# A change to a kernel

A Trainium2 kernel in Tile. Each change is traced through the code before it is run; then its result is given, and at the end why.

## The inputs

From the reference program:

~~~python
kernel_name = 'mk_flamingo_gated_d4_seqx_r8_0dbdb7'
~~~

The reference program's inputs, by name, type and shape:

~~~text
x: float32 [2, 256, 256]
ctx_2048: float32 [2, 512, 256]
mask_BxS2_bk0: bool [2, 512]
g_xattn: float32 [4]
g_ffn: float32 [4]
L0_ffn_W_up: float32 [1024, 256]
L0_ffn_W_gate: float32 [1024, 256]
L0_ffn_W_down: float32 [256, 1024]
L1_xattn_Wq: float32 [256, 2048]
L1_xattn_Wk: float32 [256, 2048]
L1_xattn_Wv: float32 [256, 2048]
L1_xattn_Wo: float32 [2048, 256]
L1_ffn_w_gate_up: float32 [2048, 256]
L1_ffn_w_down: float32 [256, 1024]
L2_xattn_Wq: float32 [256, 256]
L2_xattn_Wg: float32 [256, 256]
L2_xattn_bg: float32 [256]
L2_xattn_Wkv: float32 [512, 256]
L2_xattn_Wo: float32 [256, 256]
L2_ffn_router_w: float32 [256, 8]
L2_ffn_gate_w: float32 [8, 256, 512]
L2_ffn_up_w: float32 [8, 256, 512]
L2_ffn_down_w: float32 [8, 512, 256]
L3_ffn_router: float32 [256, 8]
L3_ffn_w_up_gate: float32 [8, 256, 352]
L3_ffn_w_down: float32 [8, 176, 256]
L3_ffn_shared_w_up_gate: float32 [256, 1408]
L3_ffn_shared_w_down: float32 [704, 256]
~~~

## The kernel

This version passes the check below. Parts that the changes do not touch are left out, as marked.

~~~python
from collections import deque
from contextlib import ExitStack
from functools import partial
import concourse.bass as bass
import concourse.tile as tile
from concourse import mybir
from concourse.masks import make_identity
from concourse._compat import with_exitstack
F32 = mybir.dt.float32
F32R = mybir.dt.float32r
I32 = mybir.dt.int32
U8 = mybir.dt.uint8
AF = mybir.ActivationFunctionType
ALU = mybir.AluOpType
AX = mybir.AxisListType
P = 128
NT = 4
D = 256
T = NT * P
B = 2
M = 512
E = 8
# ... lines 23 to 28 left out
CAP = 160
J = 704
JCH = [(i * P, min(P, J - i * P)) for i in range(6)]
FCH = [(i * P, P) for i in range(8)]
# ... lines 33 to 35 left out
def flamingo(ctx: ExitStack, tc: tile.TileContext, a: dict, out: bass.AP):
    nc = tc.nc
    def pool(name, bufs, space=None):
# ... lines 39 to 41 left out
    q4 = pool("q4", Q4)
# ... lines 43 to 45 left out
    ps_acc = pool("ps_acc", 2, bass.MemoryType.PSUM)
    x = const.tile([P, NT, D], F32, name="x")
    ctx_nat = const.tile([P, B, 2, 2 * D], F32, name="ctx_nat")
    ctxT = const.tile([P, B, 2, M], F32, name="ctxT")
# ... lines 50 to 86 left out
    router3 = const.tile([P, 2, E], F32, name="router3")
    nc.sync.dma_start(router3, a["router3"].rearrange("(k p) e -> p k e", p=P))
# ... lines 89 to 96 left out
    before = const.tile([P, P], F32R, name="before")
# ... lines 98 to 112 left out
    for e in range(E):
        nc.gpsimd.memset(rev[:, :, e : e + 1], float(E - e))
    base3 = const.tile([P, NT, E], F32, name="base3")
    for e in range(E):
        last_const = nc.gpsimd.memset(base3[:, :, e : e + 1], float(CAP * e))
    dram = pool("slots", 1, bass.MemoryType.DRAM)
    xg = dram.tile([E * CAP, D], F32, name="xg")
    og = dram.tile([E * CAP, D], F32, name="og")
# ... lines 121 to 144 left out
    line, pool_line, pe_line = [], [], []
    def inline(i, line=line):
        if line:
            if line[-1] is not None:
                behind(i, line[-1], "in the order of the text")
            line[:] = [i]
        return i
    def norm_stats(n):
        st = small.tile([P, 6], F32, tag="st", name="st", bufs=4)
        mv = small.tile([P, 2], F32, tag="mv", name="mv", bufs=4)
        rstd = small.tile([P, 1], F32, tag="rstd", name="rstd", bufs=4)
        inline(nc.vector.bn_stats(st, x[:, n, :]))
        inline(nc.vector.bn_aggr(mv, st))
        inline(nc.gpsimd.tensor_tensor(rstd, mv[:, 1:2], eps_ln, ALU.add), pool_line)
        inline(nc.gpsimd.tensor_tensor(rstd, rstd, less_half, ALU.pow), pool_line)
        return mv[:, 0:1], rstd
    def norm_apply(n, xn, stats):
        inline(nc.vector.tensor_scalar(xn[:, n, :], x[:, n, :], *stats, ALU.subtract, ALU.mult))
    def norm_tiles(take, xn=None):
        ready = 0 if xn is None else NT
        if xn is None:
            xn = q4.tile([P, NT, D], F32, tag="q4", name="xn")
        for n in range(NT):
            if not ready:
                norm_apply(n, xn, norm_stats(n))
            tr = ps_tr.tile([P, 2, P], F32, tag="tr", name="tr")
            for k in range(2):
                inline(nc.tensor.transpose(tr[:, k, :], xn[:, n, k * P : (k + 1) * P], ident), pe_line)
            take(n, tr)
        return xn
    def tokens(t, n):
        return t[:, n // 2, :, n % 2 * P : (n % 2 + 1) * P]
    def batch(t, k, ts=slice(0, T)):
        return t[:, ts.start // 256 : ts.stop // 256, k, :]
    def normed_T(keep=False):
        xT = q4.tile([P, B, 2, 256], F32, tag="q4", name="xT")
        xn = norm_tiles(lambda n, tr: nc.scalar.copy(tokens(xT, n), tr))
        return (xn, xT) if keep else xT
    def by_batch(chunks, split=2):
        for b in range(B):
            for ci in range(split):
                yield ci, chunks[ci], slice(b * 256, (b + 1) * 256)
        for ci in range(split, len(chunks)):
            yield ci, chunks[ci], slice(0, T)
    def mm(shape=None):
        return ps_mm.tile(shape or [P, 512], F32, tag="mm", name="mm")
    def chain(dst, pairs):
        for i, (lhsT, rhs) in enumerate(pairs):
            inline(nc.tensor.matmul(dst, lhsT=lhsT, rhs=rhs, start=(i == 0), stop=(i == len(pairs) - 1)), pe_line)
    def add_to_x(n, acc, scalar, cols=slice(0, D)):
        return inline(nc.vector.scalar_tensor_tensor(x[:, n, cols], acc, scalar, x[:, n, cols], ALU.mult, ALU.add))
    def softmax_rows(scores, total):
        nmax = small.tile([P, 1], F32, tag="nmax", name="nmax")
        nc.vector.reduce_max(nmax, scores, axis=AX.X, negate=True)
        pr = q2.tile([P, M], F32, tag="q2", name="prob")
        nc.scalar.activation(pr, scores, AF.Exp, bias=nmax, accum_out=total)
        return pr
    silus = []
# ... lines 203 to 209 stand in the diff
                ps[ci] = mm(), mm()
            pa, pb = ps[ci]
            for w, p in ((act_w, pa), (lin_w, pb)):
                chain(p[:sz, ts], [(w(k, off, sz), batch(xT, k, ts)) for k in range(2)])
            if ts.stop == T:
# ... lines 215 to 220 stand in the diff
            chain(acc, [(hT[ci // 2][:sz, ci % 2, n * P : (n + 1) * P], w(ci, sz)) for ci, (_, sz) in enumerate(chunks)])
            add_to_x(n, acc, scalar(n))
    signs, scales, bounds, parts = [], [], [], []
    def ternary_sum(w):
        part = small.tile([P, 1], F32, tag="tq", name="tq_part")
        inline(nc.vector.tensor_reduce(part, w, AX.X, ALU.add, apply_absolute_value=True))
        parts.append(part)
    def ternary_scale(tot):
        i = nc.tensor.matmul(tot, lhsT=ones, rhs=parts[len(scales)], start=True, stop=True)
        sc = small.tile([P, 3], F32, tag="tq_sc", name="tq_sc", bufs=3)
        inline(nc.vector.tensor_scalar(sc[:, 0:1], tot, 1.0 / (1024 * D), 1e-8, ALU.mult, ALU.add))
        inline(nc.vector.tensor_scalar_mul(sc[:, 1:2], sc[:, 0:1], 0.5))
        inline(nc.vector.tensor_scalar_mul(sc[:, 2:3], sc[:, 0:1], -0.5))
        scales.append(sc[:, 0:1])
        bounds.append(sc)
        return i
    below = deque()
    def ternary_below(w):
        for i in range(2):
            wi, sc = l0_w[w][:, i * 1024 : (i + 1) * 1024], bounds[w]
            t = q4.tile([P, 1024], F32, tag="q4", name="tern")
            inline(nc.gpsimd.tensor_scalar(t, wi, sc[:, 2:3], None, ALU.is_lt), pool_line)
            below.append((wi, sc, t))
    def ternary_signs():
        for _ in range(2):
            wi, sc, t = below.popleft()
            signs.append(q4.tile([P, 1024], F32R, tag="q4", name="signs"))
            inline(nc.vector.scalar_tensor_tensor(signs[-1], wi, sc[:, 1:2], t, ALU.is_gt, ALU.subtract))
    def halves(hi, lo, v):
        top = q2.tile([P, T], F32, tag="q2", name="top")
# ... lines 251 to 257 left out
    xn = q4.tile([P, NT, D], F32, tag="q4", name="xn")
# ... lines 259 to 261 left out
    line.append(None)
# ... lines 263 to 268 left out
    for i in range(2):
        inline(nc.vector.reduce_sum(par[:, i : i + 1], same_head[:, i::2, 0], axis=AX.X))
# ... lines 271 to 280 left out
    def queries(tiles, stats):
        for n, st in zip(tiles, stats):
            norm_apply(n, xn, st)
            for i in range(2):
                inline(nc.vector.tensor_scalar(qm[:, n, i, :], xn[:, n, :], par[:, i : i + 1], 0.25, ALU.mult, ALU.mult))
# ... lines 286 to 289 left out
    for b in range(B):
# ... lines 291 to 301 left out
    def l0_scores(n, i, half):
        b, hf = n // 2, n % 2
        ps = [ps_l0.tile([P, 2, D], F32, tag="s0", name="s0") for _ in range(4)]
# ... lines 305 to 310 left out
        es = [q2.tile([P, 2, D], F32, tag="q2", name="e0") for _ in range(4)]
        for j in range(4):
            exps.append(nc.scalar.activation(es[j], ps[j], AF.Exp))
        return es
    def l0_values(n, i, half, es, acc):
        b, hf = n // 2, n % 2
        for k in range(2):
            c = 2 * half + k
            for j in range(4):
                in_turn(nc.tensor.matmul(acc[32 * j : 32 * j + 32, :], lhsT=vo[:, b, c, 4 * hf + j, i, :],
                                         rhs=es[j][:, k, :], start=(c == 0), stop=(c == 3)))
    def l0_join(i, acc, mixed):
        for m in range(2):
# ... lines 324 to 326 left out
            else:
                inline(nc.vector.scalar_tensor_tensor(mixed[:, m, :], acc, ours, mixed[:, m, :], ALU.mult, ALU.add))
    def l0_exchange(mixed, scale=False, end=False):
        p = ps_acc.tile([P, 2, D], F32, tag="acc", name="den") if end else ps_l0.tile([P, 2, D], F32, tag="s0", name="den")
# ... lines 331 to 341 left out
    xn0 = q4.tile([P, NT, D], F32, tag="q4", name="xn")
    mixed, acc, es, stats = {}, {}, {}, {}
    for s in range(18):
        n = s // 4
        if s < 16:
            es[s] = l0_scores(n, s // 2 % 2, s % 2)
        if 1 <= s <= 16:
            m, i, half = (s - 1) // 4, (s - 1) // 2 % 2, (s - 1) % 2
            if half == 0:
                acc[m, i] = ps_acc.tile([P, D], F32, tag="acc", name="acc")
            l0_values(m, i, half, es.pop(s - 1), acc[m, i])
# ... lines 353 to 361 left out
        if s % 4 == 2 and s < 16:
            mixed[n] = q2.tile([P, 2, D], F32, tag="q2", name="mixed")
            l0_join(0, acc[n, 0], mixed[n])
            if n == 0:
                queries([2, 3], [norm_stats(m) for m in (2, 3)])
            else:
                ternary_signs()
            if n:
                norm_apply(n - 1, xn0, stats[n - 1])
# ... lines 371 to 374 left out
        if s % 4 == 1 and s > 1:
            den = l0_exchange(mixed[n - 1], n == 2, n == 4)
            l0_finish(n - 1, den, mixed[n - 1])
            stats[n - 1] = norm_stats(n - 1)
            if n < 3:
                ternary_below(n)
    norm_apply(3, xn0, stats[3])
    line.clear()
    pool_line.clear()
    l0_psum.close()
    ps_mm = pool("ps_mm", 4, bass.MemoryType.PSUM)
    ps_tr = pool("ps_tr", 2, bass.MemoryType.PSUM)
    HD = 128
    def l1_values_of(g):
        v = slab[:, 8 + 2 * (g % 2) : 10 + 2 * (g % 2), :].rearrange("p s (m c) -> p (s m) c", m=4)
        for mt in range(8):
            p = mm()
# ... lines 392 to 395 left out
    def l1_keys_of(h):
        kT = q4.tile([P, B * M], F32, tag="q4", name="kT")
        for b in range(B):
            p = mm()
            chain(p, [(l1_w[h // 4][1][:, k, (h % 4) * HD : (h % 4 + 1) * HD], ctxT[:, b, k, :])
                      for k in range(2)])
            nc.scalar.copy(kT[:, b * M : (b + 1) * M], p)
        return kT
    v_next = l1_values_of(0)
    def transposed(pr, dst, view=None):
        tr = ps_tr.tile([P, 4, P], F32, tag="tr", name="tr")
        for c in range(4):
            inline(nc.tensor.transpose(tr[:, c, :], pr[:, c * P : (c + 1) * P] if view is None else view(pr, c), ident), pe_line)
        evict(dst, tr)
    def dense_ffn(layer, act, lin, dn):
        xT = normed_T()
        aw = act.rearrange("p (k e) -> p k e", k=2)
# ... lines 413 to 419 stand in the diff
        def split(n, tr):
            top = q1.tile([P, 2, P], F32, tag="q1", name="topx")
            nc.vector.tensor_scalar(top.bitcast(I32), tr.bitcast(I32), -4096, None, ALU.bitwise_and)
            nc.scalar.copy(tokens(xs[0], n), top)
            nc.vector.tensor_sub(tokens(xs[1], n), tr, top)
        norm_tiles(split, xn0)
        s2 = small.tile([P, 1], F32, tag="s2", name="s2", bufs=1)
        nc.vector.tensor_mul(s2, scales[1], scales[2])
        nc.vector.tensor_mul(s2, s2, gf(0))
        outs = [ps_acc.tile([P, T], F32, tag="acc", name="outT") for _ in range(2)]
        def l0_down(c, h):
            w = signs[4 + c // 4].rearrange("p (c d) -> p c d", d=D)[:, c % 4, :]
            for dh in range(2):
                for i in range(2):
                    nc.tensor.matmul(outs[dh], lhsT=w[:, dh * P : (dh + 1) * P], rhs=h[:, i, :],
                                     start=(c == 0 and i == 0), stop=(c == 7 and i == 1))
        ps = {}
        for c, _, ts in by_batch(FCH):
            if c not in ps:
                ps[c] = mm(), mm()
            for w, p in zip((0, 2), ps[c]):
                chain(p[:, ts], [(signs[w + k][:, c * P : (c + 1) * P], batch(h, k, ts)) for k in range(2) for h in xs])
            if ts.stop == T:
                s = q2.tile([P, T], F32, tag="q2", name="silu")
                nc.scalar.activation(s, ps[c][0], AF.Silu, scale=scales[0])
                nc.vector.tensor_mul(s, s, ps[c][1])
                h = q4.tile([P, 2, T], F32R, tag="q4", name="hT")
# ... lines 447 to 449 left out
        for dh in range(2):
            p = outs[dh]
            o = q2.tile([P, T], F32, tag="q2", name="o0")
# ... lines 453 to 457 left out
            nc.vector.scalar_tensor_tensor(cols, tr, s2, cols, ALU.mult, ALU.add)
# ... lines 459 to 461 left out
    xT = normed_T()
    def l1_scores(b, qT, kT):
        cols = slice(b * 256, (b + 1) * 256)
        es = []
        for half in range(2):
            s = mm([P, 2, D])
# ... lines 468 to 472 left out
            es.append(e)
        t = q2.tile([P, 2, D], F32, tag="q2", name="t1")
        nc.vector.tensor_add(t, es[0], es[1])
        nc.vector.tensor_add(t[:, 0, :], t[:, 0, :], t[:, 1, :])
        return es, t
    def l1_attend(b, hl, v, es, t, oT):
        acc = ps_acc.tile([P, 2, D], F32, tag="acc", name="acc")
        chain(acc[:, 0, :], [(v[:, b * 4 + c, hl * HD : (hl + 1) * HD], es[c // 2][:, c % 2, :]) for c in range(4)])
# ... lines 481 to 486 left out
    def l1_out(g, oTs):
        wo = l1_w[g][3]
        for n in range(NT):
            acc = ps_acc.tile([P, D], F32, tag="acc", name="acc")
# ... lines 491 to 497 left out
    for g in range(4):
        v, oTs = v_next, []
        for hl in range(4):
            h = 4 * g + hl
            kT = keys.popleft()
            qT = q2.tile([P, T], F32, tag="q2", name="qT")
            p = mm()
            chain(p, [(l1_w[g][0][:, k, hl * HD : (hl + 1) * HD], batch(xT, k)) for k in range(2)])
            nc.scalar.activation(qT, p, AF.Copy, scale=HD ** -0.5)
            oT = q2.tile([P, T], F32, tag="q2", name="oT")
            oTs.append(oT)
            for b in range(B):
                es, t = l1_scores(b, qT, kT)
                later(lambda b=b, hl=hl, v=v, es=es, t=t, oT=oT: l1_attend(b, hl, v, es, t, oT), 1)
# ... lines 512 to 521 left out
    iota = q4.tile([P, SL], F32, tag="q4", name="iota")
    iota_i = q4.tile([P, SL], I32, tag="q4", name="iota_i")
# ... lines 524 to 532 left out
    near1 = small.tile([P, E], F32, tag="near", name="near", bufs=1)
    far = small.tile([P, E], F32, tag="far", name="far", bufs=1)
    nc.vector.tensor_copy(near1, iota[:, 1:512:64])
    nc.vector.tensor_scalar(far, near1, -1.0, 449.0, ALU.mult, ALU.add)
# ... lines 537 to 545 left out
    nc.gpsimd.dma_start(xg.rearrange("(g p) d -> p g d", p=P), zero.unsqueeze(1).to_broadcast([P, E * CAP // P, D]))
# ... lines 547 to 553 left out
    k2 = [q4.tile([P, 4, D], F32, tag="q4", name="k2") for _ in range(B)]
    v2 = [q4.tile([P, 3, 2, P + 1], F32, tag="q4", name="v2") for _ in range(3)]
    for t in v2:
        nc.gpsimd.memset(t[:, :, :, P : P + 1], 1.0)
    kv = q2.tile([P, B, 2, P], F32, tag="q2", name="kv")
    ks = small.tile([P, B, 2, 8], F32, tag="ks2", name="ks2", bufs=1)
    for t in (line, pe_line):
# ... lines 561 to 566 left out
    def positives(dst, z, t):
        inline(nc.vector.scalar_tensor_tensor(dst, z, 0.0, t, ALU.max, ALU.add))
    def keys2(mt):
        p = mm()
# ... lines 571 to 576 left out
    def products2(w, b):
        p = mm([P, 2, 256])
# ... lines 579 to 581 left out
    gate2 = q4.tile([P, 2, T], F32, tag="q4", name="gate2")
# ... lines 583 to 587 left out
    def summary2(b):
        for dh in range(2):
            p = ps_acc.tile([P, D], F32, tag="acc", name="acc")
# ... lines 591 to 595 left out
            inline(nc.vector.scalar_tensor_tensor(kv[:, b, dh, :], p[:, 0:P], 0.5, same_flat, ALU.mult, ALU.mult))
    def sums2(b):
        den = ps_acc.tile([P, 2, 2, 8], F32, tag="acc", name="den2")
# ... lines 599 to 601 left out
        num = mm([P, 2, 256])
# ... lines 603 to 610 left out
    def gated2(b, num):
        for i in range(2):
            g = gate2[:, :, (2 * b + i) * P : (2 * b + i + 1) * P]
            inline(nc.vector.scalar_tensor_tensor(g, g, 1.0, num[:, :, i * P : (i + 1) * P], ALU.add, ALU.mult))
    def spread2(wide_r):
        rs = ps_tr.tile([P, 2, 2, P], F32, tag="tr", name="tr")
        for i in range(2):
            for dh in range(2):
                inline(nc.tensor.transpose(rs[:, i, dh, :], wide_r[:, i, dh * P : (dh + 1) * P], ident), pe_line)
# ... lines 620 to 624 left out
    def out2(n):
        acc = ps_acc.tile([P, D], F32, tag="acc", name="acc")
        chain(acc, [(gate2[:, dh, n * P : (n + 1) * P], woT2[:, dh, :]) for dh in range(2)])
        add_to_x(n, acc, gx(2))
    xn = q4.tile([P, NT, D], F32, tag="q4", name="xn")
    for n in range(NT - 1):
        norm_apply(n, xn, norm_stats(n))
    last = norm_stats(NT - 1)
    dst0, z0 = keys2(0)
    t0 = negatives(z0)
    norm_apply(NT - 1, xn, last)
    positives(dst0, z0, t0)
    whole_keys2(1)
    xT = q4.tile([P, B, 2, 256], F32, tag="q4", name="xT")
    norm_tiles(lambda n, tr: nc.scalar.copy(tokens(xT, n), tr), xn)
    qry2 = q4.tile([P, B, 2, 256], F32, tag="q4", name="qry2")
    zs = [products2(wq2, b) for b in range(B)]
    ts = [negatives(z) for z in zs]
    for b in range(B):
        positives(qry2[:, b], zs[b], ts[b])
# ... lines 645 to 656 left out
    xn = q4.tile([P, NT, D], F32, tag="q4", name="xn")
    stats2 = [norm_stats(n) for n in range(2)]
    whole_keys2(7)
    for n in range(2):
        norm_apply(n, xn, stats2[n])
    gates2(1)
    summary2(1)
    xT = q4.tile([P, B, 2, 256], F32, tag="q4", name="xT")
    lgt = mm([P, NT, E])
    def logits2(n):
        tr = ps_tr.tile([P, 2, P], F32, tag="tr", name="tr")
        for k in range(2):
            inline(nc.tensor.transpose(tr[:, k, :], xn[:, n, k * P : (k + 1) * P], ident), pe_line)
        nc.scalar.copy(tokens(xT, n), tr)
        return lambda: chain(lgt[:, n, :], [(tokens(xT, n)[:, k, :], router2[:, k, :]) for k in range(2)])
    xh = q4.tile([P, NT, D], F32R, tag="q4", name="xh")
    xl = q4.tile([P, NT, D], F32R, tag="q4", name="xl")
# ... lines 674 to 678 left out
    rest = [logits2(n) for n in range(2)]
    num, wide_r = sums2(1)
    gated2(1, num)
    for n in range(2):
        halves2(n)
    for fn in rest:
        fn()
    scaled2(1, spread2(wide_r))
    stats2 = []
    for n in (2, 3):
        out2(n)
        stats2.append(norm_stats(n))
    for n in (2, 3):
        norm_apply(n, xn, stats2[n - 2])
    rest = [logits2(n) for n in (2, 3)]
# ... lines 694 to 704 stand in the diff
        for i in range(1, NT):
            inline(nc.tensor.matmul(p[:, i:, :], lhsT=ones_r, rhs=hot[:, 0 : NT - i, :], start=False, stop=(i == NT - 1)),
                   pe_line)
        return p
    def rtile(shape=(P, NT, E), dtype=F32):
        return small.tile(list(shape), dtype, tag=f"r{len(shape)}", name="route", bufs=12)
    def wide(t):
        return t.unsqueeze(2).to_broadcast([P, NT, E])
    def first_max(scores):
        m, s = rtile((P, NT)), rtile((P, NT))
        hot = rtile()
        inline(nc.vector.reduce_max(m, scores, axis=AX.X))
        inline(nc.vector.tensor_tensor(hot, scores, wide(m), ALU.is_equal))
        inline(nc.vector.tensor_mul(hot, hot, rev))
        inline(nc.vector.reduce_max(s, hot, axis=AX.X))
        first = rtile(dtype=F32R)
        inline(nc.vector.tensor_tensor(first, hot, wide(s), ALU.is_equal))
        return m, first
    prob = rtile()
    last = nc.scalar.activation(prob, lgt, AF.Exp, scale=-1.0)
# ... lines 725 to 727 left out
    top, hot = first_max(prob)
# ... lines 729 to 732 left out
    place = ranks(hot)
    counts = mm([P, NT, E])
    chain(counts, [(ones_r, hot)])
    hot = hot.bitcast(F32)
# ... lines 737 to 742 left out
    inline(nc.vector.tensor_tensor(u, place, near1.unsqueeze(1).to_broadcast([P, NT, E]), ALU.add))
    inline(nc.vector.scalar_tensor_tensor(t, place, 64.0, hot, ALU.is_lt, ALU.mult))
    inline(nc.vector.tensor_mul(v, t, u))
    early = rtile((P, NT))
    inline(nc.vector.reduce_sum(early, v, axis=AX.X))
    inline(nc.vector.tensor_scalar_add(early, early, -1.0))
    there = [q4.tile([P, SL], F32R, tag="q4", name="there") for _ in range(NT)]
# ... lines 750 to 755 left out
    inline(nc.vector.reduce_sum(count, counts.rearrange("p n e -> p e n"), axis=AX.X))
    inline(nc.vector.tensor_tensor(steps, count.unsqueeze(2).to_broadcast([P, E, 14]),
                                   iota[:, 64:512:BLK].unsqueeze(1).to_broadcast([P, E, 14]), ALU.is_gt))
    inline(nc.vector.reduce_sum(nb, steps, axis=AX.X))
    cum = q1.tile([P, E, E], F32, tag="q1", name="cum")
    inline(nc.vector.tensor_tensor(cum, upto, nb.unsqueeze(1).to_broadcast([P, E, E]), ALU.mult))
    inline(nc.vector.reduce_sum(end, cum, axis=AX.X))
    inline(nc.vector.tensor_sub(nb, end, nb))
    inline(nc.vector.scalar_tensor_tensor(nb, nb, float(BLK), far, ALU.mult, ALU.add))
    inline(nc.vector.tensor_scalar(t, place, 64.0, None, ALU.is_ge))
    inline(nc.vector.tensor_tensor(t, t, nb.unsqueeze(1).to_broadcast([P, NT, E]), ALU.mult))
    inline(nc.vector.tensor_add(t, t, u))
    inline(nc.vector.tensor_mul(t, t, hot))
    slot = rtile((P, NT))
    inline(nc.vector.reduce_sum(slot, t, axis=AX.X))
# ... lines 771 to 777 left out
    inline(nc.vector.reduce_sum(owner, ended, axis=AX.X))
    owner_i = small.tile([P, E], I32, tag="owner_i", name="owner_i", bufs=1)
    inline(nc.vector.tensor_scalar(owner_i, owner, float(E - 1), None, ALU.min))
    _, owners = nc.values_load_multi_w_load_instructions(
        owner_i[0:1, :], engines=[mybir.EngineType.SP], min_val=0, max_val=E - 1,
        skip_runtime_bounds_check_because="a count, cut at 7")
    xsT = [q4.tile([P, SL], F32, tag="q4", name="xsT") for _ in range(2)]
    for k in range(2):
        p = mm()
# ... lines 787 to 789 left out
    inline(nc.vector.tensor_tensor(diag, ident.unsqueeze(1).to_broadcast([P, NT, P]),
                                   slot.unsqueeze(2).to_broadcast([P, NT, P]), ALU.mult))
# ... lines 792 to 794 left out
    line.clear()
    row = q2.tile([P, T], F32, tag="q2", name="row")
    def second_rows():
        p = mm([P, 2, SL - 512])
# ... lines 799 to 802 left out
        p = mm()
# ... lines 804 to 807 left out
    def l2_up(q):
        pa, pb = mm(), mm()
        for w, ps in ((0, pa), (1, pb)):
            for k in range(2):
                for j in range(4):
                    inline(nc.tensor.matmul(ps[j * BLK : (j + 1) * BLK, :],
                                            lhsT=xsT[k][:, (4 * q + j) * BLK : (4 * q + j + 1) * BLK],
                                            rhs=gu2[:, home(q, j), w, k, :], start=(k == 0), stop=(k == 1)), pe_line)
# ... lines 816 to 818 left out
        s = q2.tile([P, T], F32, tag="q2", name="silu")
        nc.scalar.activation(s, pa, AF.Silu)
        h = q2.tile([P, T], F32, tag="q2", name="h2")
        nc.vector.tensor_mul(h, s, pb)
        return h
    def l2_turn(h):
        hT = q2.tile([P, 4, P], F32, tag="q2", name="hT2")
        transposed(h, hT)
        return hT
    def l2_down(q, hT):
        acc = ps_tr.tile([P, D], F32, tag="tr", name="acc2")
        for c in range(4):
            for j in range(4):
                inline(nc.tensor.matmul(acc[j * BLK : (j + 1) * BLK, :], lhsT=hT[:, c, j * BLK : (j + 1) * BLK],
                                        rhs=dn2[:, home(q, j), c, :], start=(c == 0), stop=(c == 3)), pe_line)
# ... lines 834 to 843 left out
    def l2_mask(q):
        back = q2.tile([P, T], F32R, tag="q2", name="back")
        nc.vector.tensor_scalar(back, row, own[:, q : q + 1], None, ALU.is_equal)
        return back
    def l2_back(q, o, back, y):
        for n in range(NT):
            for i in range(2):
                inline(nc.tensor.matmul(y[n // 2][:, n % 2, :], lhsT=back[:, n * P : (n + 1) * P], rhs=o[:, i, :],
                                        start=(q == 0 and n % 2 == 0 and i == 0),
                                        stop=(q == QUADS - 1 and n % 2 == 1 and i == 1)), pe_line)
    y = [ps_acc.tile([P, 2, D], F32, tag="acc", name="y2") for _ in range(2)]
    hTs, os, backs = {}, {}, {}
    for q in range(QUADS + 2):
        if q < QUADS:
            h = l2_up(q)
        if q == 4:
            sh = [load(4 + k, f"l3_sh{k}") for k in range(2)]
# ... lines 861 to 873 left out
    pe_line.clear()
    shd = slab[:, 0, 0 : 6 * D].rearrange("p (c d) -> p c d", d=D)
    nc.sync.dma_start(shd[:, 0:5, :], a["l3_shd"][0 : 5 * P, :].rearrange("(c p) d -> p c d", p=P))
    nc.sync.dma_start(shd[0:64, 5, :], a["l3_shd"][5 * P : J, :])
    fill = small.tile([P, 2 * B, 2], F32, tag="fill3", name="fill3", bufs=1)
    named = small.tile([P, 8], F32, tag="named", name="named", bufs=1)
    nc.gpsimd.tensor_copy(named, mask_u8)
    nc.gpsimd.tensor_scalar(fill.rearrange("p h r -> p (h r)"), named, -1.0, 1e30, ALU.add, ALU.mult)
    none = const.tile([P, B], F32, name="none")
    p = ps_tr.tile([P, B, 4], F32, tag="tr", name="tr")
    nc.tensor.matmul(p.rearrange("p b c -> p (b c)"), lhsT=ones, rhs=named, start=True, stop=True)
    nc.vector.reduce_sum(none, p, axis=AX.X)
    nc.vector.tensor_scalar(none, none, 0.0, None, ALU.is_le)
    for t in (line, pe_line):
        t.append(None)
    xn = q4.tile([P, NT, D], F32, tag="q4", name="xn")
    xT = q4.tile([P, B, 2, 256], F32, tag="q4", name="xT")
    ctxT_rows3 = ctxT.rearrange("p b k (h i r) -> p b k h i r", h=2, r=2)
    stats3, es3 = {}, {}
    def l3_stats(n):
        add_to_x(n, y[n // 2][:, n % 2, :], c2[:, n : n + 1])
        stats3[n] = norm_stats(n)
    def l3_turned(n):
        tr = ps_tr.tile([P, 2, P], F32, tag="tr", name="tr")
        for k in range(2):
            inline(nc.tensor.transpose(tr[:, k, :], xn[:, n, k * P : (k + 1) * P], ident), pe_line)
        nc.scalar.copy(tokens(xT, n), tr)
    def l3_scores(b, ps, ts):
        for hf in range(2):
            for r in range(2):
                chain(ps[hf][:, r, ts], [(ctxT_rows3[:, b, k, hf, :, r], xT[:, b, k, ts]) for k in range(2)])
    def l3_exps(b, ps):
        es = []
        for hf in range(2):
            e = q2.tile([P, 2, D], F32, tag="q2", name="e3")
            for r in range(2):
                nc.scalar.activation(e[:, r, :], ps[hf][:, r, :], AF.Exp, bias=fill[:, 2 * b + hf, r : r + 1], scale=1.0 / 16.0)
            es.append(e)
        t = q2.tile([P, 2, D], F32, tag="q2", name="t3")
        inline(nc.vector.tensor_add(t, es[0], es[1]))
        inline(nc.vector.tensor_add(t[:, 0, :], t[:, 0, :], t[:, 1, :]))
        return es, t
    def l3_sums(b, t):
# ... lines 917 to 919 left out
        d, r = (small.tile([P, 2], F32, tag="d3", name="d3", bufs=4) for _ in range(2))
        inline(nc.vector.tensor_scalar(d, den, none[:, b : b + 1], None, ALU.add))
# ... lines 922 to 927 left out
    def l3_values(n, es, g):
        acc = ps_acc.tile([P, D], F32, tag="acc", name="acc")
        chain(acc, [(es[hf][:, r, n % 2 * P : (n % 2 + 1) * P], ctx_nat[:, n // 2, hf, r * D : (r + 1) * D])
                    for hf in range(2) for r in range(2)])
        add_to_x(n, acc, g[:, n % 2 : n % 2 + 1])
    ps3 = [[mm([P, 2, D]) for _ in range(2)] for _ in range(B)]
    l3_stats(0)
    l3_stats(1)
    norm_apply(0, xn, stats3[0])
    l3_stats(2)
    norm_apply(1, xn, stats3[1])
    l3_stats(3)
    norm_apply(2, xn, stats3[2])
    norm_apply(3, xn, stats3[3])
    for n in range(2):
        l3_turned(n)
        l3_scores(0, ps3[0], slice(n * P, (n + 1) * P))
# ... lines 945 to 988 stand in the diff
            i = nc.gpsimd.indirect_dma_start(
                out=xg, out_offset=bass.IndirectOffsetOnAxis(ap=goes[:, k, n : n + 1], axis=0),
                in_=xn[:, n, :], in_offset=None, bounds_check=E * CAP - 1, oob_is_err=False)
# ... lines 992 to 999 stand in the diff
    nc.vector.tensor_scalar_add(w1, w2_, 1.0)
    nc.vector.reciprocal(w1, w1)
    nc.vector.tensor_mul(w2_, w2_, w1)
    for k, w in enumerate((w1, w2_)):
        nc.vector.tensor_mul(kept[:, k, :], kept[:, k, :], w)
    nc.vector.tensor_scalar_mul(kept, kept, gf(3))
    xgT = slab[:, 1:3, 0 : E * CAP]
    xg_rows = xg.rearrange("(g r p) d -> g p r d", p=P, r=2)
    for g in range(5):
        t = q2.tile([P, 2, D], F32, tag="q2", name="xg_sb")
        back = nc.sync.dma_start(t, xg_rows[g])
        for i in sent:
            tc.add_manual_dep(back.ins, i.ins.name, mybir.DependencyInfo(mybir.DependencyClass.Sync, mybir.DependencyReason.DATA),
                              reason="rows of every scatter are read")
        tr = ps_tr.tile([P, 4, P], F32, tag="tr", name="tr")
# ... lines 1015 to 1018 left out
    def l3_hidden(e):
        gu = gu3[e // 2].rearrange("p (e k i) -> p e k i", e=2, k=2)[:, e % 2]
        cols = slice(e * CAP, (e + 1) * CAP)
        pa, pb = mm([88, 2, CAP]), mm([88, 2, CAP])
# ... lines 1023 to 1025 left out
        s = q2.tile([88, 2, CAP], F32, tag="q2", name="silu3")
        nc.scalar.activation(s, pa, AF.Silu)
        hT = q2.tile([88, 2, CAP], F32, tag="q2", name="hT3")
        nc.vector.tensor_mul(hT, s, pb)
        return hT
    def l3_down(e, hT):
        dw = dn3[e // 4].rearrange("p (e c d) -> p e c d", e=4, d=D)[:, e % 4]
        acc = ps_acc.tile([80, 2, D], F32, tag="acc", name="acc")
        for h in range(2):
            chain(acc[:, h, :], [(hT[:, c, h * 80 : h * 80 + 80], dw[:, c, :]) for c in range(2)])
        o = q2.tile([80, 2, D], F32, tag="q2", name="o3")
        evict(o, acc)
        nc.sync.dma_start(og[e * CAP : (e + 1) * CAP, :].rearrange("(h p) d -> p h d", p=80), o)
    for e in range(E):
        hT = l3_hidden(e)
        later(lambda e=e, hT=hT: l3_down(e, hT), 1)
    flush()
    down(hS, JCH, lambda c, s: shd[:s, c, :], lambda n: gf(3))
    for n in range(NT):
        o = q2.tile([P, 2, D], F32, tag="q2", name="o3g")
        for k in range(2):
            nc.gpsimd.indirect_dma_start(
                out=o[:, k, :], out_offset=None, in_=og,
                in_offset=bass.IndirectOffsetOnAxis(ap=slots[:, k, n : n + 1], axis=0))
        for k in range(2):
            add_to_x(n, o[:, k, :], kept[:, k, n : n + 1])
        nc.sync.dma_start(out[n * P : (n + 1) * P, :], x[:, n, :])
    off = small.tile([P, 2], F32, tag="off", name="off", bufs=1)
    nc.vector.tensor_reduce(off[:, 0:1], all_t, AX.X, ALU.max)
    nc.vector.reciprocal(off[:, 0:1], off[:, 0:1])
    nc.vector.tensor_reduce(off[:, 1:2], all_r, AX.X, ALU.max)
# ... lines 1057 to 1060 left out
    good = ps_acc.tile([P, D], F32, tag="acc", name="good")
    nc.tensor.matmul(good[:, 0:1], lhsT=ones, rhs=off[:, 0:1], start=True, stop=True)
    bad = small.tile([P, 1], I32, tag="bad", name="bad", bufs=1)
    nc.vector.tensor_scalar(bad, good[:, 0:1], float(P), None, ALU.is_lt)
    return nc.values_load(bad[0:1, 0:1], min_val=0, max_val=1, skip_runtime_bounds_check_because="a comparison's result is 0 or 1")
@with_exitstack
def general(ctx: ExitStack, tc: tile.TileContext, a: dict, out: bass.AP):
    nc = tc.nc
    def pool(name, bufs, space=None):
# ... lines 1070 to 1077 left out
    ps_mm = pool("ps_mm", 4, bass.MemoryType.PSUM)
    ps_tr = pool("ps_tr", 2, bass.MemoryType.PSUM)
    ps_acc = pool("ps_acc", 2, bass.MemoryType.PSUM)
    x = const.tile([P, NT, D], F32, name="x")
    nc.sync.dma_start(x, a["x"].rearrange("(n p) d -> p n d", p=P))
    ctx_nat = const.tile([P, B, 2, 2 * D], F32, name="ctx_nat")
# ... lines 1084 to 1087 left out
    ctxT = const.tile([P, 2, B * M], F32, name="ctxT")
# ... lines 1089 to 1092 left out
    mask_words = const.tile([P, B * M // 4], I32, name="mask_words")
# ... lines 1094 to 1099 left out
    router3 = const.tile([P, 2, E], F32, name="router3")
    nc.scalar.dma_start(router3, a["router3"].rearrange("(k p) e -> p k e", p=P))
# ... lines 1102 to 1109 left out
    tiles, finished = {}, set()
    def load_more():
        while len(tiles) < len(order):
# ... lines 1113 to 1122 left out
            if nm == "l3_shd":
                w = wpool.tile([P, 6, D], F32, tag="w", name=nm)
                nc.sync.dma_start(w[:, 0:5, :], a[nm][0 : 5 * P, :].rearrange("(c p) d -> p c d", p=P))
                nc.sync.dma_start(w[0:64, 5, :], a[nm][5 * P : J, :])
# ... lines 1127 to 1139 left out
    before = const.tile([P, P], F32, name="before")
# ... lines 1141 to 1150 left out
    for i in range(2):
        nc.vector.reduce_sum(par[:, i : i + 1], same_head[:, i::2, 0], axis=AX.X)
# ... lines 1153 to 1156 left out
    for e in range(E):
        nc.gpsimd.memset(rev[:, :, e : e + 1], float(E - e))
# ... lines 1159 to 1179 left out
    def layernorm():
# ... lines 1181 to 1183 left out
        xn = xnp.tile([P, NT, D], F32, tag="xn", name="xn", bufs=1)
# ... lines 1185 to 1189 left out
        for n in range(NT):
            nc.vector.tensor_scalar(xn[:, n, :], x[:, n, :], mv[:, n, 0:1], rstd[:, n : n + 1],
                                    ALU.subtract, ALU.mult)
        return xn
    def normed_T():
        xn = layernorm()
        xT = xnp.tile([P, 2, T], F32, tag="xT", name="xT")
        for k in range(2):
            tr = ps_tr.tile([P, NT, P], F32, tag="tr", name="tr")
            for n in range(NT):
                nc.tensor.transpose(tr[:, n, :], xn[:, n, k * P : (k + 1) * P], ident)
            evict(xT[:, k, :], tr.rearrange("p n t -> p (n t)"))
        return xT
    def mm(shape=None):
        return ps_mm.tile(shape or [P, 512], F32, tag="mm", name="mm")
    def chain(dst, pairs):
        for i, (lhsT, rhs) in enumerate(pairs):
            nc.tensor.matmul(dst, lhsT=lhsT, rhs=rhs, start=(i == 0), stop=(i == len(pairs) - 1))
    def add_to_x(n, acc, scalar, cols=slice(0, D)):
        nc.vector.scalar_tensor_tensor(x[:, n, cols], acc, scalar, x[:, n, cols], ALU.mult, ALU.add)
    def softmax_rows(scores, total):
        nmax = small.tile([P, 1], F32, tag="nmax", name="nmax")
        nc.vector.reduce_max(nmax, scores, axis=AX.X, negate=True)
# ... lines 1213 to 1215 left out
    def hidden(xT, chunks, act_w, lin_w, hT):
        for ci, (off, sz) in enumerate(chunks):
            pa, pb = mm(), mm()
            chain(pa[:sz, :], [(act_w(k, off, sz), xT[:, k, :]) for k in range(2)])
            chain(pb[:sz, :], [(lin_w(k, off, sz), xT[:, k, :]) for k in range(2)])
            s = work.tile([P, T], F32, tag="silu", name="silu", bufs=3)
            nc.scalar.activation(s[:sz, :], pa[:sz, :], AF.Silu)
            nc.vector.tensor_mul(hT[:sz, ci, :], s[:sz, :], pb[:sz, :])
    def down(hT, chunks, w, scalar):
        for n in range(NT):
            acc = ps_acc.tile([P, D], F32, tag="acc", name="acc")
            chain(acc, [(hT[:sz, ci, n * P : (n + 1) * P], w(ci, sz)) for ci, (_, sz) in enumerate(chunks)])
            add_to_x(n, acc, scalar(n))
    xn = layernorm()
# ... lines 1230 to 1263 left out
        nc.vector.tensor_reduce(part, w, AX.X, ALU.add, apply_absolute_value=True)
# ... lines 1265 to 1281 left out
            acc = ps_acc.tile([P, D], F32, tag="acc", name="acc")
# ... lines 1283 to 1289 left out
    def dense_ffn(layer, act, lin, dn):
        xT = normed_T()
        aw = tiles[act].rearrange("p (k e) -> p k e", k=2)
        lw = tiles[lin].rearrange("p (k e) -> p k e", k=2)
        dw = tiles[dn].rearrange("p (c d) -> p c d", d=D)
        hT = big.tile([P, 8, T], F32, tag="big", name="hT")
# ... lines 1296 to 1318 left out
    xT = normed_T()
# ... lines 1320 to 1330 left out
        acc = ps_acc.tile([P, D], F32, tag="acc", name="acc")
# ... lines 1332 to 1336 left out
            acc = ps_acc.tile([P, D], F32, tag="acc", name="acc")
# ... lines 1338 to 1390 left out
            p = ps_acc.tile([P, D], F32, tag="acc", name="acc")
# ... lines 1392 to 1397 left out
    xT = normed_T()
# ... lines 1399 to 1420 left out
        acc = ps_acc.tile([P, D], F32, tag="acc", name="acc")
# ... lines 1422 to 1424 left out
    def router_logits(xT, router):
        p = ps_acc.tile([P, NT, E], F32, tag="acc", name="acc")
        for n in range(NT):
            chain(p[:, n, :], [(xT[:, k, n * P : (n + 1) * P], router[:, k, :]) for k in range(2)])
        return p
# ... lines 1430 to 1433 left out
    def first_max(scores):
        m, s = rtile((P, NT)), rtile((P, NT))
        hot = rtile()
        nc.vector.reduce_max(m, scores, axis=AX.X)
        nc.vector.tensor_tensor(hot, scores, wide(m), ALU.is_equal)
        nc.vector.tensor_mul(hot, hot, rev)
        nc.vector.reduce_max(s, hot, axis=AX.X)
        nc.vector.tensor_tensor(hot, hot, wide(s), ALU.is_equal)
        return m, hot
    xT = normed_T()
# ... lines 1444 to 1448 left out
    top, hot = first_max(prob)
# ... lines 1450 to 1457 left out
    for e in range(E):
        gu = tiles[f"l2_gu{e}"].rearrange("p (w k i) -> p w k i", w=2, k=2)
        hT = big.tile([P, 4, T], F32, tag="big", name="hT2")
        hidden(xT, ICH2, lambda k, o, s, gu=gu: gu[:, 0, k, o : o + s], lambda k, o, s, gu=gu: gu[:, 1, k, o : o + s], hT)
# ... lines 1462 to 1469 left out
    nc.vector.reduce_max(gvalid, mask16, axis=AX.X)
    nc.vector.tensor_scalar(gvalid, gvalid, 16.0, gx(3), ALU.mult, ALU.mult)
    xT = normed_T()
# ... lines 1473 to 1489 left out
        acc = ps_acc.tile([P, D], F32, tag="acc", name="acc")
# ... lines 1491 to 1496 left out
    xT = normed_T()
    p = router_logits(xT, router3)
    hS = big.tile([P, 6, T], F32, tag="big", name="hS")
    sh = [tiles[f"l3_sh{k}"] for k in range(2)]
    hidden(xT, JCH, lambda k, o, s: sh[k][:, o : o + s], lambda k, o, s: sh[k][:, J + o : J + o + s], hS)
    lg = rtile()
    nc.vector.tensor_copy(lg, p)
    m1, hot1 = first_max(lg)
    rest = rtile()
# ... lines 1506 to 1508 left out
    m2, hot2 = first_max(rest)
# ... lines 1510 to 1515 left out
    sel = rtile()
    nc.vector.tensor_add(sel, hot1, hot2)
    place = ps_acc.tile([P, NT, E], F32, tag="acc", name="acc")
# ... lines 1519 to 1534 left out
    for e in range(E):
        gu = tiles[f"l3_gu{e // 2}"].rearrange("p (e k i) -> p e k i", e=2, k=2)[:, e % 2]
        hT = big.tile([88, 2, T], F32, tag="big", name="hT3")
        hidden(xT, ICH3, lambda k, o, s, gu=gu: gu[:, k, o : o + s], lambda k, o, s, gu=gu: gu[:, k, 176 + o : 176 + o + s], hT)
# ... lines 1539 to 1601 left out
~~~

## The check

Each version is built for the chip and then run in the instruction-level simulator with its race detector on. The run must end, and the outputs must be finite and agree with the reference within bounds. A version can fail by a data race, a semaphore race, a deadlock, NaN or inf, wrong values, a read of memory that it has not written, or a refusal by the build. The simulator fills memory that was never written with NaN and refuses most reads of bytes that still belong to an earlier tile. Tile gives a tile its slot at its first write; tiles of one tag take their slots in the order in which the code first writes them, while other ready work may be reordered; a deadlock over slots is found when the kernel is built.

## Change 1, to the kernel above

~~~diff
--- before.py
+++ after.py
@@ -203,7 +203,7 @@
     def load_table(fn, last, why):
         t = small.tile([P, 1], F32, tag="warm", name="warm", bufs=1)
         behind(nc.scalar.activation(t, eps_ln, fn), last, why)
-    def hidden(xT, chunks, act_w, lin_w, hT):
+    def hidden(xT, chunks, act_w, lin_w, hT, pause=lambda ci, b: False):
         ps = {}
         for ci, (off, sz), ts in by_batch(chunks):
             if ci not in ps:
@@ -215,6 +215,8 @@
                 s = q2.tile([P, T], F32, tag="q2", name="silu")
                 silus[:] = [nc.scalar.activation(s[:sz, :], pa[:sz, :], AF.Silu)]
                 nc.vector.tensor_mul(hT[ci // 2][:sz, ci % 2, :], s[:sz, :], pb[:sz, :])
+            if pause(ci, ts.stop // T):
+                yield
     def down(hT, chunks, w, scalar):
         for n in range(NT):
             acc = ps_acc.tile([P, D], F32, tag="acc", name="acc")
@@ -413,7 +415,8 @@
         lw = lin.rearrange("p (k e) -> p k e", k=2)
         dw = dn.rearrange("p (c d) -> p c d", d=D)
         hT = [q4.tile([P, 2, T], F32, tag="q4", name="hT") for _ in range(4)]
-        hidden(xT, FCH, lambda k, o, s: aw[:, k, o : o + s], lambda k, o, s: lw[:, k, o : o + s], hT)
+        for _ in hidden(xT, FCH, lambda k, o, s: aw[:, k, o : o + s], lambda k, o, s: lw[:, k, o : o + s], hT):
+            pass
         down(hT, FCH, lambda c, s: dw[:, c, :], lambda n: gf(layer))
     def ternary_ffn():
         xs = [q4.tile([P, B, 2, 256], F32R, tag="q4", name="xs") for _ in range(2)]
@@ -694,11 +697,6 @@
     for fn in rest:
         fn()
     load_dn2(3)
-    def router_logits(xT, router):
-        p = ps_acc.tile([P, NT, E], F32, tag="acc", name="acc")
-        for n in range(NT):
-            chain(p[:, n, :], [(tokens(xT, n)[:, k, :], router[:, k, :]) for k in range(2)])
-        return p
     def ranks(hot):
         p = ps_acc.tile([P, NT, E], F32, tag="acc", name="acc")
         inline(nc.tensor.matmul(p, lhsT=before, rhs=hot, start=True, stop=False), pe_line)
@@ -945,44 +943,68 @@
     for n in (2, 3):
         l3_turned(n)
     l3_scores(1, ps3[1], slice(0, 256))
+    es3 = [l3_exps(b, ps3[b]) for b in range(B)]
+    xn = q4.tile([P, NT, D], F32, tag="q4", name="xn")
+    xT = q4.tile([P, B, 2, 256], F32, tag="q4", name="xT")
+    lgt = ps_mm.tile([P, NT, E], F32, tag="mm", name="lgt")
+    def l3_logits(n):
+        chain(lgt[:, n, :], [(tokens(xT, n)[:, k, :], router3[:, k, :]) for k in range(2)])
     for b in range(B):
-        es, t = l3_exps(b, ps3[b])
+        es, t = es3[b]
         g = l3_sums(b, t)
         for n in (2 * b, 2 * b + 1):
             l3_values(n, es, g)
-    line.clear()
-    pe_line.clear()
-    xn, xT = normed_T(keep=True)
-    p = router_logits(xT, router3)
+            stats3[n] = norm_stats(n)
+            if n:
+                norm_apply(n - 1, xn, stats3[n - 1])
+            if n == 2:
+                for m in range(2):
+                    l3_turned(m)
+    norm_apply(3, xn, stats3[3])
+    l3_logits(0)
+    l3_logits(1)
     lg = rtile()
-    nc.vector.tensor_copy(lg, p)
+    hS = [q4.tile([P, 2, T], F32, tag="q4", name="hS") for _ in range(3)]
+    def second_batch(ci, b):
+        if (ci, b) == (1, 0):
+            for n in (2, 3):
+                l3_turned(n)
+            for n in (2, 3):
+                l3_logits(n)
+            return True
+        return (ci, b) == (1, 1)
+    shared = hidden(xT, JCH, lambda k, o, s: sh[k][:, o : o + s], lambda k, o, s: sh[k][:, J + o : J + o + s], hS, second_batch)
+    next(shared)
+    next(shared)
+    inline(nc.vector.tensor_copy(lg, lgt))
     m1, hot1 = first_max(lg)
     hot1 = hot1.bitcast(F32)
     rest = rtile()
-    nc.vector.tensor_scalar(rest, hot1, -1.0, 1.0, ALU.mult, ALU.add)
-    nc.vector.tensor_mul(rest, rest, lg)
-    nc.vector.scalar_tensor_tensor(rest, hot1, -3.0e38, rest, ALU.mult, ALU.add)
+    inline(nc.vector.tensor_scalar(rest, hot1, -1.0, 1.0, ALU.mult, ALU.add))
+    inline(nc.vector.tensor_mul(rest, rest, lg))
+    inline(nc.vector.scalar_tensor_tensor(rest, hot1, -3.0e38, rest, ALU.mult, ALU.add))
     m2, hot2 = first_max(rest)
     hot2 = hot2.bitcast(F32)
     sel = rtile(dtype=F32R)
-    nc.vector.tensor_add(sel, hot1, hot2)
+    inline(nc.vector.tensor_add(sel, hot1, hot2))
     place = ranks(sel)
     near, fits = rtile(), rtile()
-    nc.vector.scalar_tensor_tensor(near, place, float(CAP - 1), base3, ALU.min, ALU.add)
-    nc.vector.tensor_scalar(fits, place, float(CAP), None, ALU.is_lt)
+    inline(nc.vector.scalar_tensor_tensor(near, place, float(CAP - 1), base3, ALU.min, ALU.add))
+    inline(nc.vector.tensor_scalar(fits, place, float(CAP), None, ALU.is_lt))
     slots = const.tile([P, 2, NT], I32, name="slots")
     goes = const.tile([P, 2, NT], I32, name="goes")
     kept = const.tile([P, 2, NT], F32, name="kept")
     for k, hot in enumerate((hot1, hot2)):
         t, s, g = rtile(), rtile((P, NT)), rtile((P, NT))
-        nc.vector.tensor_mul(t, hot, near)
-        nc.vector.reduce_sum(s, t, axis=AX.X)
-        nc.vector.tensor_copy(slots[:, k, :], s)
+        inline(nc.vector.tensor_mul(t, hot, near))
+        inline(nc.vector.reduce_sum(s, t, axis=AX.X))
+        inline(nc.vector.tensor_copy(slots[:, k, :], s))
         t = rtile()
-        nc.vector.tensor_mul(t, hot, fits)
-        nc.vector.reduce_sum(kept[:, k, :], t, axis=AX.X)
-        nc.vector.scalar_tensor_tensor(g, kept[:, k, :], -4096.0, s, ALU.mult, ALU.add)
-        nc.vector.tensor_scalar_add(goes[:, k, :], g, 4096.0)
+        inline(nc.vector.tensor_mul(t, hot, fits))
+        inline(nc.vector.reduce_sum(kept[:, k, :], t, axis=AX.X))
+        inline(nc.vector.scalar_tensor_tensor(g, kept[:, k, :], -4096.0, s, ALU.mult, ALU.add))
+        inline(nc.vector.tensor_scalar_add(goes[:, k, :], g, 4096.0))
+    line.clear()
     sent = []
     for n in range(NT):
         for k in range(2):
@@ -992,8 +1014,9 @@
             for other in sent:
                 tc.declare_no_dep(i.ins, other.ins, reason="disjoint rows")
             sent.append(i)
-    hS = [q4.tile([P, 2, T], F32, tag="q4", name="hS") for _ in range(3)]
-    hidden(xT, JCH, lambda k, o, s: sh[k][:, o : o + s], lambda k, o, s: sh[k][:, J + o : J + o + s], hS)
+    for _ in shared:
+        pass
+    pe_line.clear()
     w1, w2_ = rtile((P, NT)), rtile((P, NT))
     nc.vector.tensor_sub(w2_, m2, m1)
     nc.scalar.activation(w2_, w2_, AF.Exp)
~~~

### Trace

1. The hunks, in diff order.
   - `hidden` gains `pause` and a `yield`, so it becomes a generator. Its PSUM tiles come from `mm()` (`ps_mm`, tag "mm").
   - `dense_ffn` now drains `hidden` with a `for` loop.
   - `router_logits` is removed from `flamingo`. It used one `ps_acc` tile.
   - Layer 3: both `l3_exps` calls move ahead of the loop. New `xn` and `xT` (q4) are made, and `lgt` is made in `ps_mm`, tag "mm". Norms and transposes are interleaved with `l3_values`, and `hS` (three q4 tiles) moves up.
   - `second_batch` writes the last two token tiles and their logits from inside `hidden`. Two `next(shared)` calls follow.
   - The router's Vector instructions become `inline`, and the two `clear()` calls move later.
   - After the scatters, the remainder of `shared` is drained.

2. Generator semantics. Does some caller now call `hidden` without running it? The printed callers in `flamingo` are `dense_ffn`, which loops over it, and layer 3, which takes two `next` steps and then loops. With the default `pause` the answer is always False, so the dense loop runs the body to its end with no yield. `general` has its own `hidden` and `router_logits`. No printed caller leaves the body unrun.

3. Names. `l3_turned(n)` reads `xn` and `xT` by closure, so after rebinding it uses the new tiles. `es3 = [...]` replaces an unused dict, and `es3[b]` is the pair that `l3_exps` returns. The old `xT` has its last reads in `l3_scores(1, ps3[1], slice(0, 256))`, which is traced before the rebinding. `tokens(xT, n)` indexes `n // 2` and `n % 2`, in range for n = 0..3 on shape [P, 2, 2, 256].

4. Residual and norm order.
   - n = 0: values, then `norm_stats(0)`.
   - n = 1: values, stats 1, apply 0.
   - n = 2: values, stats 2, apply 1, then turned 0 and 1. Both `xn` rows are written by then.
   - n = 3: values, stats 3, apply 2; after the loop, apply 3.
   
   Turned 2 and 3 come later, inside `second_batch`. Each row of `xn` is written before its transpose. The tags st, mv and rstd have four buffers, and each apply trails its stats by one tile. No unwritten read appears here.

5. Order of trips in `hidden` over `JCH`, which has six chunks. `by_batch` with split 2 yields (0, 0:256), (1, 0:256), (0, 256:512), (1, 256:512), then (2, 0:512) up to (5, 0:512). `ts.stop // T` is 256 // 512 = 0 on the first two trips and 1 afterwards. So `pause` sees (0,0) false, (1,0) true after issuing turned and logits 2 and 3, (0,1) false, (1,1) true. The first `next` stops after trip two and the second after trip four. The `xT` columns 256:512 are written on trip two's pause, ahead of the trip-three read. This data order holds.

6. The "mm" slots. The pool is `ps_mm = pool("ps_mm", 4, bass.MemoryType.PSUM)`, so four slots of one bank each. Together with `ps_tr` 2 and `ps_acc` 2 this uses the 8 banks that the Trainium skill's PSUM page gives. `ps3` holds four "mm" tiles, whose readers are the activations of `l3_exps`. Those need nothing later, so the four slots come free. How the den in `l3_sums` is allocated is left out; the count below does not need it.

7. Question: how many "mm" tiles are live once `lgt` has been written? First writes in code order:
   - `l3_logits(0)` writes `lgt`: one slot.
   - Trip (0,0): `ps[0] = mm(), mm()`, chains into `pa[:sz, 0:256]` and `pb[:sz, 0:256]`: slots two and three.
   - Trip (1,0): `ps[1] = mm(), mm()`, chain into its `pa`: slot four; chain into its `pb`: a fifth tile.
   
   The fifth needs one of the four to be released.

8. What each holder needs in order to release.
   - `pa`, `pb` of chunk 0: their last readers are the Silu activation and `tensor_mul` under `if ts.stop == T`, which run only on trip three. They also need chunk 0's matmuls over 256:512.
   - `pa` of chunk 1: the same on trip four.
   - `lgt`: its last reader is `inline(nc.vector.tensor_copy(lg, lgt))`, traced after both `next` calls. It reads all four rows of `lgt`, so it needs `l3_logits(2)` and `l3_logits(3)`, issued in `second_batch` after the chain into chunk 1's `pb`.

9. Could the scheduler move the logits for tiles 2 and 3 ahead of the fifth tile's matmul and so release `lgt`? `chain` issues each matmul with `inline(..., pe_line)`, and `inline` calls `behind(i, line[-1], "in the order of the text")` when the list holds an instruction. The body of `behind` is left out; its use and reason string say that the new instruction follows the last one. `pe_line` was armed by `for t in (line, pe_line): t.append(None)` before `l3_turned`, and the change deletes the `pe_line.clear()` that stood ahead of the router, leaving one only after `shared` is drained. So the order is kept through this region: chunk 1's `pb` matmuls, then transposes 2 and 3, then logits 2 and 3. Turned 2 and 3 are in the same list, so they cannot jump ahead either.

10. Closing the cycle. The matmul into chunk 1's `pb` waits for a "mm" slot. The release of `lgt` waits for `tensor_copy`, which waits for logits 2 and 3, which stand behind that matmul. The releases of chunk 0's pair and chunk 1's `pa` wait for trips three and four, whose matmuls also stand behind it. All four holders depend on the waiter. The old code avoided this: its logits tile came from `ps_acc`, and `hidden` ran whole, with only the four tiles of chunks 0 and 1 live together.

11. Remaining places. `rtile` has twelve buffers per tag, and the router creates tiles in the same sequence as before. `ranks(sel)` takes a `ps_acc` tile after `l3_values` has finished with that tag. `inline` on the Vector router adds order only in text direction; its inputs are earlier in the text. In the scatters, `xn` is the new tile, fully written by `norm_apply(3, ...)`. Nothing here precedes the cycle of step 10. The q4 and q2 capacities are not printed, so their sums cannot be formed.

12. Weighing. Five "mm" tiles must coexist in four slots, and the Tensor order list forbids the one reordering that could free `lgt`. This holds on every schedule and is met when the slots are assigned, before any value is computed. The forecast is a slot deadlock found at build, on the first write of chunk 1's second accumulator in layer 3's shared expert.

Verdict before the run: it deadlocks (chance of passing: 4 in 100).

### Result

The version deadlocked.

~~~text
DeadlockException: Deadlock detected!
Tile mm_3619 (needed by I-3622, InstMatmult from kernel.py::193) is waiting for a slot of tag 'mm' (without tag= or offset=, a tile's tag is its name) of pool 'ps_mm' (bufs=4); all of that tag's slots are held by lgt_3517, mm_3612, mm_3613, mm_3618.
If the tiles on a line above must be live at the same time, raise bufs= for their tag or give some of them another tag.
  line 1619, in kernel: with tile.TileContext(nc) as tc:
~~~

## Trying a fix

Step 10 found this fault, with the count of step 7: `mm_3619` is the fifth tile, chunk 1's `pb`; the holders are `lgt_3517`, chunk 0's pair `mm_3612` and `mm_3613`, and chunk 1's `pa`, `mm_3618`; `bufs=4`. `lgt` must leave that tag.

~~~diff
--- before.py
+++ after.py
@@ -947,5 +947,5 @@
     xn = q4.tile([P, NT, D], F32, tag="q4", name="xn")
     xT = q4.tile([P, B, 2, 256], F32, tag="q4", name="xT")
-    lgt = ps_mm.tile([P, NT, E], F32, tag="mm", name="lgt")
+    lgt = ps_acc.tile([P, NT, E], F32, tag="acc", name="lgt")
     def l3_logits(n):
         chain(lgt[:, n, :], [(tokens(xT, n)[:, k, :], router3[:, k, :]) for k in range(2)])
~~~

Chunks 0 and 1 now fill the four "mm" slots alone, and trips three and four release them. `lgt` is first written after the last `l3_values`; `place` can take the other "acc" slot, so both of the pool's two suffice, with no added bank. The hidden risk is in q2 and q4, whose capacities are not printed: both batches' exponentials are live together, and `hS` starts before the scatters release `xn`. That risk looks small. Chance of passing: 87 in 100.

The patched version passed the check.

The pass confirms that the logits fit in `ps_acc` and that no second fault stood behind the deadlock under the check; the patched version was not run on a chip. The patch cures the fault for the check and keeps the interleaving. It gives up one of the two "acc" slots from `l3_logits(0)` until `tensor_copy(lg, lgt)`. That `lgt` must leave the tag was too strong: the message also offers a higher `bufs`, for which another PSUM pool would have to give up a bank, since by step 6 the three pools fill all eight.

## Why change 1 failed

The rule is that a tile waits while every slot of its tag is held, and that a slot comes back only after all accesses of its holder. The check's text says that a slot is taken at the first write; the release rule is Tile's. Before the change the logits sat in `ps_acc`, inside `router_logits`, so the "mm" slots held exactly the two pairs of `hidden`.

On a chip. The build stops while the instructions are being ordered, so no program exists and nothing reaches a chip.

The trace in hindsight. The forecast was right, and for the right cause. Steps 7 to 10 decided it and hold.

Step 9 rested on the left-out body of `behind`, read from its use and its reason string. The reported deadlock fits that reading: the later logits did not move ahead of the waiting matmul. Step 11 left the q4 and q2 totals open; the pass of the patched version shows that they cause no deadlock, since the patch changes only where `lgt` lives.

To carry over. When a change interleaves a long-lived PSUM accumulator with a generator that holds two pairs of tiles, count the tiles of that tag live at once against `bufs`, and check whether the accumulator's last reader stands behind the waiting matmul in an enforced Tensor order.
